# A change to a kernel

A Trainium2 kernel in raw Bass for eight cores. Each change is traced through the code before it is run; then its result is given, and at the end why.

## The inputs

From the reference program:

~~~python
kernel_name = 'mk_conv_seq_d2_conv_nhwc256_r4_4aea4e'
~~~

The reference program's inputs, by name, type and shape, before any split over the cores:

~~~text
x: float32 [32, 56, 56, 64]
L0_conv_kernel: float32 [3, 3, 64]
L1_conv_afno_w1: float32 [2, 16, 4, 32]
L1_conv_afno_b1: float32 [2, 16, 32]
L1_conv_afno_w2: float32 [2, 16, 32, 4]
L1_conv_afno_b2: float32 [2, 16, 4]
L1_conv_wq: float32 [64, 64]
L1_conv_bq: float32 [64]
L1_conv_wk: float32 [64, 64]
L1_conv_bk: float32 [64]
L1_conv_wv: float32 [64, 64]
L1_conv_bv: float32 [64]
L1_conv_lnk_g: float32 [8, 8]
L1_conv_lnk_b: float32 [8, 8]
L1_conv_lnv_g: float32 [8, 8]
L1_conv_lnv_b: float32 [8, 8]
L1_conv_wo: float32 [64, 64]
L1_conv_bo: float32 [64]
L1_conv_w_up: float32 [512, 64]
L1_conv_b_up: float32 [512]
L1_conv_w_down: float32 [64, 512]
L1_conv_b_down: float32 [64]
L1_conv_n1_g: float32 [64]
L1_conv_n1_b: float32 [64]
L1_conv_n2_g: float32 [64]
L1_conv_n2_b: float32 [64]
L1_conv_n3_g: float32 [64]
L1_conv_n3_b: float32 [64]
~~~

## The kernel

This version passes the check below. Parts that the changes do not touch are left out, as marked.

~~~python
from contextlib import ExitStack
import numpy as np
import concourse.bass as bass
import concourse.mybir as mybir
F32 = mybir.dt.float32
F32R = mybir.dt.float32r
ALU = mybir.AluOpType
ACT = mybir.ActivationFunctionType
AX_X = mybir.AxisListType.X
B, H, W, C = 32, 56, 56, 64
CORES = 8
BC = B // CORES
PAIRS = BC // 2
TOK = H * W
KW = W // 2 + 1
FREQ = KW * H
NB, EXP, HEADS = 16, 8, 8
BS, DH = C // NB, C // HEADS
HID = BS * EXP
RELU_DVE = [(5, 6, 7)] + [(0, 3, 6)] * 7
FF = C * EXP
EPS, LAM = 1e-5, 0.01
P = 128
BANK = 512
T2 = 2 * W
NT = H // 2
CH = 8 * W
NCH = TOK // CH
# ... lines 29 to 37 stand in the diff
KV_AHEAD, KV_LAG = 6, 6
LN1_FROM = NCH - 2
XT_BANKS = (0, 1)
DOWN_BANKS = (7, 6, 7, 6, 7, 1, 0)
# ... lines 42 to 45 left out
NEXT_DVE = NCH - 2
# ... lines 47 to 53 left out
def constants():
    def angle(a, b, n):
        return 2 * np.pi * ((np.outer(a, b)) % n) / n
    k_w, k_h, pos = np.arange(KW), np.arange(H), np.arange(W)
    eye2 = np.eye(2)
    a = angle(pos, k_w, W)
    one = np.stack([np.cos(a), -np.sin(a)], -1) / np.sqrt(W)
    dft_w = np.einsum("ab,wkr->awbkr", eye2, one).reshape(T2, DW)
    a = angle(pos, k_h, H)
    dft_h = np.empty((H, 2, 2, H))
    dft_h[:, 0, 0], dft_h[:, 0, 1] = np.cos(a), -np.sin(a)
    dft_h[:, 1, 0], dft_h[:, 1, 1] = np.sin(a), np.cos(a)
    dft_h = (dft_h / np.sqrt(H)).reshape(2 * H, 2 * H)
    a = angle(k_h, pos, H)
    parts = [np.stack([np.cos(a), np.sin(a)], -1), np.stack([-np.sin(a), np.cos(a)], -1)]
    idft_h = [np.einsum("ab,khr->akbhr", eye2, q / np.sqrt(H)).reshape(2 * H, 4 * H) for q in parts]
    a = angle(k_w, pos, W)
    twice = np.where((k_w == 0) | (k_w == W // 2), 1.0, 2.0)[:, None]
# ... lines 72 to 77 stand in the diff
    def sum_to_first(n):
        rest, first = np.eye(n), np.zeros((n, n))
        rest[0, 1:], rest[0, 0], first[:, 0] = -1, 0, 1
        return rest, first
    head_rest, head_first = (np.kron(np.eye(P // DH), m) for m in sum_to_first(DH))
    image_rest, image_first = (np.kron(np.eye(2), m) for m in sum_to_first(C))
# ... lines 84 to 90 stand in the diff
def laid_out(w):
    f = np.float32
    out = {}
    def pair_col(v):
        return np.tile(np.asarray(v).reshape(C), 2).reshape(P, 1)
    def pair_diag(m):
        z = np.zeros((P, P), f)
        z[:C, :C] = m
        z[C:, C:] = m
        return z
    k = np.asarray(w["L0_conv_kernel"])
# ... lines 102 to 118 stand in the diff
    names = ["n1_g", "n1_b", "n2_g", "n2_b", "n3_g", "n3_b", "bq", "bk", "bv", "bo", "lnv_g", "lnv_b", "b_down"]
    out["w_cols"] = np.concatenate([pair_col(w["L1_conv_" + n]) for n in names], 1)
    for n in ("wq", "wk", "wv", "wo"):
        m = np.asarray(w["L1_conv_" + n])
# ... lines 123 to 126 left out
    for n in ("lnk_g", "lnk_b"):
        out["r_" + n] = np.broadcast_to(np.tile(np.asarray(w["L1_conv_" + n]).reshape(C), 2), (P, P))
    w_up, w_down = np.asarray(w["L1_conv_w_up"]), np.asarray(w["L1_conv_w_down"])
    out["w_up"] = np.tile(w_up.T, (2, 1))
    out["b_up"] = np.asarray(w["L1_conv_b_up"]).reshape(UC, P).T
    out["w_down"] = w_down.T.reshape(UC, P, C).transpose(1, 0, 2).reshape(P, UC * C)
    out["w_n3_b0"] = np.concatenate([np.asarray(w["L1_conv_n3_b"]), np.zeros(C, f)]).reshape(P, 1)
    return {n: np.ascontiguousarray(v, dtype=f) for n, v in out.items()}
# ... lines 135 to 141 stand in the diff
def packed(arrays):
    joined, places = {}, {}
    for group, names in GROUPS.items():
        at, parts = 0, []
        for n in names:
            a = arrays[n]
            parts.append(np.concatenate([a, np.zeros((P - a.shape[0], a.shape[1]), a.dtype)]))
            places[n] = (group, at, a.shape)
            at += a.shape[1]
        joined[group] = np.ascontiguousarray(np.concatenate(parts, 1))
    assert sorted(places) == sorted(arrays)
    return joined, places
def build(nc, x, out, groups, places):
    ctx = ExitStack()
    with ctx:
        def sb(name, shape, dt=F32):
            return ctx.enter_context(nc.sbuf_tensor(name, shape, dt))
        stored = ctx.enter_context(nc.semaphore("stored"))
        sems = []
        def sem(name):
            s = ctx.enter_context(nc.semaphore(name))
            sems.append(s)
            return s
        big = sb("big", [P, 2 * 2 * UC * CH])
        used = groups["prep"].shape[1]
        group_sb = {"first": sb("first_w", list(groups["first"].shape)), "kept": sb("kept_w", list(groups["kept"].shape)),
                    "prep": big[:, 0:used]}
        wt = {n: group_sb[group][0:shape[0], at:at + shape[1]] for n, (group, at, shape) in places.items()}
# ... lines 170 to 176 stand in the diff
        kv_w = sb("kv_w", [P, 2 * P])
        wo_v, wq_g, gc = sb("wo_v", [P, P]), sb("wq_g", [P, P]), sb("gc", [P, P])
        cb0, qb = sb("cb0", [P, 1]), sb("qb", [P, 1])
        y_b = sb("y_b", [P, 1])
        kvb_col = sb("kvb_col", [P, 2])
        up_b = sb("up_b", [P, UC])
        clip_lo, clip_hi = sb("clip_lo", [P, 1]), sb("clip_hi", [P, 1])
        dc_b, dc_s = sb("dc_b", [P, 1]), sb("dc_s", [P, 1])
        xin = sb("xin", [P, TOK])
        x1 = sb("x1", [P, TOK])
        flat = sb("flat", [P, H * ZW])
        zw = flat[:, :].rearrange("p (k h r) -> p k h r", h=H, r=2)
        x3 = flat[:, 0:TOK]
        tk = sb("tk", [P, 2 * KP * P])
# ... lines 191 to 201 stand in the diff
        m_hid = big
        kc = big[:, 0, 0:7, :].rearrange("p a b -> p (a b)")[:, 0:6 * BANK].rearrange(
            "p (n c) -> p n c", c=BANK)
        kv_sq = big[:, 1, 0:5, :].rearrange("p a b -> p (a b)")[:, 0:4 * BANK].rearrange(
            "p (n c) -> p n c", c=BANK)
        vhat = sb("vhat", [P, 3, 2, P])
        khat = sb("khat", [P, 3, 2, P + 2])
        sx = sb("sx", [P, 2 * FREQ])
        spec = sx[:, :].rearrange("p (b f) -> p b f", b=2)
        vw = sx[:, :].rearrange("p (h k r) -> p h k r", h=H, r=2)
        sq = sb("sq", [P, 2, BANK])
        clip = sq
        ln_sum, ln_std, ln_rstd = (sb("ln_" + n, [P, NT * 2]) for n in ("sum", "std", "rstd"))
        kv_sum, kv_std = (sb("kv_" + n, [P, 2, BANK // DH]) for n in ("sum", "std"))
        tap_p = sb("tap_p", [P, (NCH - NEXT_DVE) * CH])
        kv_rstd = sb("kv_rstd", [P, 4, BANK // DH])
        eps = sb("eps", [P, 1])
        kv_masked, kvt = sb("kv_masked", [P, P]), sb("kvt", [P, P])
        t1 = sb("t1", [P, P])
        mix = sb("mix", [P, P])
        ps = ctx.enter_context(nc.psum_tensor("ps", [P, 8, BANK], F32))
        first_in, top_in, low_in, prep_in, kept_in = (
            sem(n) for n in ("first_in", "top_in", "low_in", "prep_in", "kept_in"))
        diag_out, conv_mm, conv_act, tap_out, conv_pool = (
            sem(n) for n in ("diag_out", "conv_mm", "conv_act", "tap_out", "conv_pool"))
        eps_set, w_mm, w_act, w_sel, w_sign, w_fold_mm = (
            sem(n) for n in ("eps_set", "w_mm", "w_act", "w_sel", "w_sign", "w_fold_mm"))
        ones_out = sem("ones_out")
# ... lines 230 to 240 stand in the diff
            sem(n) for n in ("st_mm", "st_act", "st_dve", "ih_mm", "v_out", "vt_mm", "vt_act", "vt_dve", "iw_mm", "x2_out"))
        ln2_mm, ln2_sq, ln2_sum, ln2_std, ln2_rstd, ln2_out, x3_mm, x3_out = (
            sem(n) for n in ("ln2_mm", "ln2_sq", "ln2_sum", "ln2_std", "ln2_rstd", "ln2_out", "x3_mm", "x3_out"))
        kv_mm, kc_out, kv_sqd, kv_summed, kv_stdd, kv_rstdd, k_hat, kv_acc = (
            sem(n) for n in ("kv_mm", "kc_out", "kv_sqd", "kv_summed", "kv_stdd", "kv_rstdd", "k_hat", "kv_acc"))
        kvt_ready, kv_chain, t1_mm, t1_out, mix_mm, mix_ready = (
            sem(n) for n in ("kvt_ready", "kv_chain", "t1_mm", "t1_out", "mix_mm", "mix_ready"))
        x4_mm, ln3_sq, ln3_sum, ln3_std, ln3_rstd, ln3_out = (
            sem(n) for n in ("x4_mm", "ln3_sq", "ln3_sum", "ln3_std", "ln3_rstd", "ln3_out"))
        ut_mm, hi_out, lo_out, up_mm, gelu_out, down_mm, res_out, o_out = (
            sem(n) for n in ("ut_mm", "hi_out", "lo_out", "up_mm", "gelu_out", "down_mm", "res_out", "o_out"))
        all_sems = range(sems[0].num, sems[-1].num + 1)
        assert len(all_sems) == len(sems)
        def bank(b, n, parts=P):
            return ps[0:parts, b, 0:n]
        def quarter(n):
            k, m = QUARTERS[n]
# ... lines 258 to 267 stand in the diff
                eng.wait_ge(v_dve, on_dve)
            else:
                eng.wait_ge(v_pool, t + 1 - on_dve)
        def norm_values(eng, t, done):
            src, by = head_tiles(t, 1)
            eng.tensor_tensor(vhat[0:T2, t % 3, :, :].rearrange("p s (h d) -> p s h d", d=DH)[:, :, :, 1:],
                              src[:, :, :, 1:], by.broadcast_to([T2, 2, P // DH, DH - 1]), ALU.mult)\
               .then_inc(done, 1)
        def head_tiles(t, which):
            src = kc[0:T2, t % 6, :].rearrange("p (s v h d) -> p s v h d", s=2, v=2, d=DH)[:, :, which]
            by = kv_rstd[0:T2, t % 4, :].rearrange("p (s v h) -> p s v h", s=2, v=2)[:, :, which]
            return src, by.unsqueeze(3)
        def st_copy(k):
            rows, o = min(T2, FREQ - k * T2), (k % 2) * 2 * P
            dst = tk_part[0:rows, k, :, :].rearrange("p r (g c) -> p g r c", c=16)
            src = ps[0:rows, ST_BANKS[k // 2], o:o + 2 * P].rearrange("p (g r c) -> p g r c", r=2, c=16)
            return dst, src
        def wait_relu(eng, job):
            step, c = divmod(job, HC)
            on_dve = sum(len(chunks) for chunks in RELU_DVE[:step]) + sum(d <= c for d in RELU_DVE[step])
            if c in RELU_DVE[step]:
                eng.wait_ge(relu_dve, on_dve)
            else:
                eng.wait_ge(relu_act, job + 1 - on_dve)
        def wait_shared(eng, even, odd, job):
            if job % 2 == 0:
                eng.wait_ge(even, job // 2 + 1)
            else:
                eng.wait_ge(odd, job // 2 + 1)
        def tap_area(t, row, n):
# ... lines 298 to 300 left out
            rows = xin[:, :].rearrange("p (h w) -> p h w", w=W)
# ... lines 302 to 305 left out
        def tap_regions(i, row, n):
            (r0, r1, c0, c1), src = tap_area(taps_from(row)[i], row, n)
            to, image = (a[:, :].rearrange("p (h w) -> p h w", w=W)[:, r0:r1, c0:c1] for a in (x1, xin))
# ... lines 309 to 316 left out
        def conv_tap(dve, i, row, n):
            to, before, src = tap_regions(i, row, n)
            dve.scalar_tensor_tensor(to, src, tap_weight(i, row), before, ALU.mult, ALU.add).then_inc(conv_done, 1)
# ... lines 320 to 322 left out
        def deviations(act, first, last, done):
            at = slice(first * 8, last * 8)
            act.activation(ln_std[0:T2, at], ln_sum[0:T2, at], ACT.Sqrt, bias=eps[0:T2, :]).then_inc(done, 1)
# ... lines 326 to 348 left out
        def ln1_squares_sum(dve, g):
            dve.wait_ge(ln1_sq, g + 1)
            dve.tensor_copy(tk[0:T2, g * BANK:(g + 1) * BANK], bank(NEXT_BANKS[g % 2], BANK, T2)).then_inc(ln1_out, 1)
# ... lines 352 to 358 left out
        def row_transform(pe, g):
            pe.wait_ge(x_norm, g + 1)
            if g >= 5:
                pe.wait_ge(dw_out, g - 4)
# ... lines 363 to 365 left out
            mm.then_inc(dw_mm, 1)
        def row_transform_copy(act, g):
            act.wait_ge(dw_mm, g + 1)
            act.activation(zw[:, :, 8 * g:8 * g + 8, :].rearrange("p k h r -> p h k r"),
                           bank(DW_BANKS[g % 5], 4 * DW).rearrange("p (h k r) -> p h k r", h=8, r=2), ACT.Copy,
                           scale=col["n1_g"]).then_inc(dw_out, 1)
        TOP_ROWS = 32
        X_PARTS = ((0, TOP_ROWS, top_in), (TOP_ROWS, H - TOP_ROWS, low_in))
        PE_ROWS = ((0, 8), (8, 4))
        DVE_ROWS = ((12, 16), (28, 12))
        POOL_ROWS = ((40, 8), (48, 8))
# ... lines 377 to 379 left out
        def wait_conv(eng, blk):
            for done, pieces, each in ((conv_act, PE_ROWS, 1), (conv_done, DVE_ROWS, len(TAPS)), (conv_pool, POOL_ROWS, len(TAPS))):
                last = [i for i, (row, n) in enumerate(pieces) if row < 8 * blk + 8 and row + n > 8 * blk]
                if last:
                    eng.wait_ge(done, each * (last[-1] + 1))
        def product_place(job):
            return parts[:, (job % PRODUCTS) * CH:(job % PRODUCTS + 1) * CH]
        with nc.Block() as block:
            @block.sync
            def _(sp):
                sp.dma_start(group_sb["first"][:, :], groups["first"]).then_inc(first_in, 16)
                for row, n, arrived in X_PARTS:
                    at = slice(row * W, (row + n) * W)
                    sp.dma_start(xin[:, at], x[0, :, at]).then_inc(arrived, 16)
                sp.dma_start(group_sb["prep"][:, :], groups["prep"]).then_inc(prep_in, 16)
                sp.dma_start(group_sb["kept"][:, :], groups["kept"]).then_inc(kept_in, 16)
            @block.gpsimd
            def _(pool):
# ... lines 398 to 401 left out
                pool.tensor_tensor(y_b[:, :], col["b_down"], col["n3_b"], ALU.add)
                pool.tensor_scalar(dc_b[:, :], col["n1_b"], float(np.sqrt(W)), None, ALU.mult)
                pool.tensor_scalar(dc_s[:, :], col["n1_b"], float(np.sqrt(TOK)), None, ALU.mult)
                for i, (row, n) in enumerate(POOL_ROWS):
                    for t in range(len(TAPS)):
                        job = i * len(TAPS) + t
                        pool.wait_ge(tap_out, job + 1)
                        if t:
# ... lines 410 to 417 stand in the diff
                pool.tensor_scalar(clip_hi[:, :], wt["b_l2"][:, :], -1.0, LAM, ALU.mult, ALU.add)
                for n in ("r_lnk_g", "r_lnk_b"):
                    pool.tensor_tensor(wt[n][:, :], wt[n][:, :], wt["k_head_mask"][:, :], ALU.mult)
            @block.tensor
            def _(pe):
                def conv_rows(i):
                    row, n = PE_ROWS[i]
                    pe.wait_ge(top_in, 16)
                    o = bank(CONV_BANKS[i], n * W).rearrange("p (h w) -> p h w", w=W)
                    pe.matmul(o, eye[:, :], xin[:, row * W:(row + n) * W].rearrange("p (h w) -> p h w", w=W),
                              start=True, stop=False)
                    for t in range(len(TAPS)):
                        (r0, r1, c0, c1), src = tap_area(t, row, n)
                        mm = pe.matmul(o[:, r0 - row:r1 - row, c0:c1], diag[:, t * P:(t + 1) * P], src,
# ... lines 432 to 442 left out
                def rows_dft(i):
                    pe.wait_ge(x_norm, i + 1)
                    if i >= 2:
                        pe.wait_ge(dw_out, i - 1)
# ... lines 447 to 449 left out
                    mm.then_inc(dw_mm, 1)
# ... lines 451 to 461 left out
                def folded_weights():
# ... lines 463 to 471 left out
                    pe.matmul(ps[:, 2, 0:P], wt["w_wqT"][:, :], rest_g[:, :], start=True, stop=True).then_inc(w_fold_mm, 1)
# ... lines 473 to 491 left out
            def _(act):
# ... lines 493 to 495 left out
                for t in range(len(TAPS)):
                    act.activation(diag[:, t * P:(t + 1) * P], eye[:, :], ACT.Copy, scale=wt["w_conv"][:, t:t + 1])\
                        .then_inc(diag_out, 1)
                def tap_products(i, taps):
                    row, n = POOL_ROWS[i]
                    for t in taps:
# ... lines 502 to 504 left out
                        _, _, src = tap_regions(t, row, n)
                        act.activation(tap_product(t, row, n, product_place(job)), src, ACT.Copy,
                                       scale=tap_weight(t, row)).then_inc(tap_out, 1)
                def conv_copy(i):
                    row, n = PE_ROWS[i]
                    act.wait_ge(conv_mm, i + 1)
                    act.activation(x1[:, row * W:(row + n) * W], bank(CONV_BANKS[i], n * W), ACT.Copy).then_inc(conv_act, 1)
                def square(i):
# ... lines 513 to 515 left out
                    act.activation(sq[0:T2, i % 2, :], bank(LN1_BANKS[i % 4], BANK, T2), ACT.Square, scale=C ** -0.5)\
# ... lines 517 to 519 left out
                    deviations(act, LN1_ORDER[i], LN1_ORDER[i] + 1, ln1_std)
                def spectrum_copy(i):
                    act.wait_ge(dw_mm, i + 1)
                    h = 8 * LN1_ORDER[i]
# ... lines 524 to 541 stand in the diff
                    minus = wt["w_l2"][64:128, :].rearrange("p (c o m) -> p c o m", o=2, m=16)[:, :, 0, :]
                    act.activation(minus, minus, ACT.Copy, scale=-1.0)
                def weight_scales():
                    act.wait_ge(prep_in, 16)
                    act.activation(rest_g[:, :], wt["k_image_rest"][:, :], ACT.Copy, scale=col["n2_g"])
                    act.activation(v_fix[:, :], wt["k_head_rest"][:, :], ACT.Copy, scale=col["lnv_g"])
                    act.activation(v_first[:, :], wt["k_head_first"][:, :], ACT.Copy, scale=col["lnv_b"])
                    act.activation(cb0[:, :], col["bo"], ACT.Identity, bias=col["n2_b"]).then_inc(w_act, 1)
                    act.wait_ge(w_act, 1)
                    act.activation(o_sel[:, :], wt["k_image_first"][:, :], ACT.Copy, scale=cb0[:, :])
                def weight_copies():
                    act.wait_ge(w_mm, 1)
                    for n, name in enumerate(("bk", "bv")):
                        act.activation(kvb_col[:, n:n + 1], ps[:, 2, 3 * P + n:3 * P + n + 1], ACT.Identity, bias=col[name])\
                            .then_inc(w_act, 1)
                    act.activation(kv_c[:, :], ps[:, 2, 0:2 * P], ACT.Copy)
                    act.activation(wo_c[:, :], ps[:, 2, 2 * P:3 * P], ACT.Copy)
                    act.wait_ge(w_act, 3)
                    for n, chosen in enumerate((k_sel, v_sel)):
                        act.activation(chosen[:, :], wt["k_image_first"][:, :], ACT.Copy, scale=kvb_col[:, n:n + 1])\
                            .then_inc(w_sel, 1)
                def bias_copies():
                    act.activation(qb[:, :], ps[:, 2, 3 * P + 2:3 * P + 3], ACT.Identity, bias=col["bq"])
                    act.wait_ge(kept_in, 16)
                    for u in range(UC):
                        cp = act.activation(up_b[:, u:u + 1], ps[:, 2, 3 * P + 3 + u:3 * P + 4 + u], ACT.Identity,
                                            bias=wt["b_up"][:, u:u + 1])
                    cp.then_inc(w_sel, 1)
                def folded_copies():
                    act.wait_ge(w_fold_mm, 1)
                    act.activation(kv_w[:, :], ps[:, 3, 0:2 * P], ACT.Copy)
                    act.activation(gc[:, :], ps[:, 3, 2 * P:3 * P], ACT.Copy)
                    act.activation(wo_v[:, :], ps[:, 3, 3 * P:4 * P], ACT.Copy)
                act.wait_ge(low_in, 16)
                tap_products(0, range(len(TAPS)))
# ... lines 577 to 591 stand in the diff
                deviation(2)
                up_high()
                spectrum_copy(0)
# ... lines 595 to 613 left out
            def _(dve):
# ... lines 615 to 622 left out
                def norm(i):
                    blk = LN1_ORDER[i]
# ... lines 625 to 654 left out
                dve.scalar_tensor_tensor(wq_g[:, :], wt["k_image_first"][:, :], qb[:, :], ps[:, 2, 0:P], ALU.mult, ALU.add)
        nc.all_engine_barrier(sems_to_clear=all_sems)
        gk, bk = wt["r_lnk_g"], wt["r_lnk_b"]
        for pair in range(PAIRS):
            final = pair == PAIRS - 1
            with nc.Block() as block:
                @block.sync
# ... lines 662 to 676 stand in the diff
                        sp.dma_start(out[pair, :, at], ostage[:, at]).then_inc(stored, 16)
                @block.tensor
                def _(pe):
                    for g, (first, n) in enumerate(KW_JOBS):
                        for i, k in enumerate(range(first, first + n)):
                            mm = pe.transpose(ps[0:T2, g, i * P:(i + 1) * P], flat[:, k * T2:(k + 1) * T2], eye[:, :])
                        mm.then_inc(zt_mm, 1)
                    for g, (first, n) in enumerate(KW_JOBS):
                        wait_shared(pe, zt_act, zt_dve, g)
                        for i, k in enumerate(range(first, first + n)):
                            mm = pe.matmul(ps[:, g, i * T2:(i + 1) * T2], tk_tile[0:T2, k, :],
                                           wt["k_dft_h"][:, :], start=True, stop=True)
                        mm.then_inc(dh_mm, 1)
# ... lines 690 to 724 stand in the diff
                        if g < 6:
                            job = len(STEPS) * HC - 6 + g
                            wait_relu(pe, job)
                            last = min(max(2 * k + 1 for k in st_pairs(g)), KW - 1)
                            pe.wait_ge(spec_out, max(i + 1 for i, (n, _) in enumerate(STEPS) if QUARTERS[n][0] <= last))
                        else:
                            pe.wait_ge(spec_out, len(STEPS))
                        for k in st_pairs(g):
                            n = min(T2, FREQ - k * T2)
                            for b in range(2):
                                o = ((k % 2) * 2 + b) * P
                                mm = pe.transpose(ps[0:n, ST_BANKS[g], o:o + P], spec[:, b, k * T2:k * T2 + n], eye[:, :])
                        mm.then_inc(st_mm, 1)
                    for step in range(len(STEPS) + 1):
                        if step < len(STEPS):
                            layer1(step)
                        if step == len(STEPS):
# ... lines 742 to 747 left out
                    for g in range(8):
                        wait_shared(pe, st_act, st_dve, g)
                        for k in st_pairs(g):
                            n = min(T2, FREQ - k * T2)
# ... lines 752 to 809 left out
                    pe.matmul(bank(0, P), kvt[:, :], wo_v[:, :], start=True, stop=True).then_inc(t1_mm, 1)
                    pe.wait_ge(t1_out, 1)
                    pe.matmul(bank(1, P), wq_g[:, :], t1[:, :], start=True, stop=True).then_inc(mix_mm, 1)
# ... lines 813 to 842 left out
                    def down(c, u):
# ... lines 844 to 850 left out
                        for b in range(2):
                            mm = pe.matmul(ps[b * C:(b + 1) * C, DOWN_BANKS[c], 0:CH],
                                           wt["w_down"][:, u * C:(u + 1) * C], m_hid[:, c % 2, 2 * u + b, :],
# ... lines 854 to 874 left out
                @block.scalar
                def _(act):
                    for g in range(0, 8, 2):
                        first, n = KW_JOBS[g]
# ... lines 879 to 897 stand in the diff
                            act.wait_ge(l2_mm, step - 1)
                        for c in (c for c in range(HC) if c not in RELU_DVE[step]):
# ... lines 900 to 906 stand in the diff
                            cp = act.activation(*st_copy(k), ACT.Copy)
                        cp.then_inc(st_act, 1)
                    for g in range(0, NT // 4, 2):
                        act.wait_ge(vt_mm, g + 1)
                        act.activation(tk[0:DW, g * BANK:(g + 1) * BANK], bank(g, BANK, DW), ACT.Copy).then_inc(vt_act, 1)
                    def kv_square(t):
# ... lines 913 to 915 left out
                        act.activation(kv_sq[0:T2, t % 4, :], bank(t % 6, BANK, T2), ACT.Square, scale=DH ** -0.5)\
                            .then_inc(kv_sqd, 1)
                    def kv_copy(t):
# ... lines 919 to 921 left out
                        act.activation(kc[0:T2, t % 6, :], bank(t % 6, BANK, T2), ACT.Copy).then_inc(kc_out, 1)
                    def kv_deviation(t):
# ... lines 924 to 926 left out
                        act.activation(kv_std[0:T2, t % 2, :], kv_sum[0:T2, t % 2, :], ACT.Sqrt, bias=eps[0:T2, :])\
                            .then_inc(kv_stdd, 1)
                    for t in range(NT // 4 + 3):
                        if t < NT // 4:
# ... lines 931 to 933 left out
                            act.activation(sq[0:T2, t % 2, :], bank(t, BANK, T2), ACT.Square, scale=C ** -0.5).then_inc(ln2_sq, 1)
# ... lines 935 to 937 left out
                        if t >= 3:
                            g = t - 3
                            act.wait_ge(x3_mm, g + 1)
                            act.activation(x3[:, g * CH:(g + 1) * CH], bank(g, CH), ACT.Copy).then_inc(x3_out, 1)
# ... lines 942 to 952 left out
                    def ln3_square(g):
# ... lines 954 to 956 left out
                        act.activation(sq[0:T2, g % 2, :], bank(g, BANK, T2), ACT.Square, scale=C ** -0.5).then_inc(ln3_sq, 1)
                    def high_parts(c):
# ... lines 959 to 961 left out
                        for b in range(2):
                            rows = slice(b * C, (b + 1) * C)
                            cp = act.activation(u_mov[rows, c % 2, b, :], ps[rows, XT_BANKS[c % 2], 0:CH], ACT.Copy)
                        cp.then_inc(hi_out, 1)
                    def residual(c):
# ... lines 967 to 969 left out
                        act.activation(ostage[:, c * CH:(c + 1) * CH], bank(XT_BANKS[c % 2], CH), ACT.Identity,
                                       bias=y_b[:, :], scale=col["n3_g"]).then_inc(res_out, 1)
# ... lines 972 to 979 left out
                    for c in range(NCH):
                        if c >= 2:
                            act.wait_ge(down_mm, c - 1)
                        for j in range(2 * UC):
                            job = c * 2 * UC + j
                            act.wait_ge(up_mm, job + 1)
                            act.activation(m_hid[:, c % 2, j, :], bank(UP_BANKS[job], CH), ACT.Gelu,
                                           bias=up_b[:, j // 2:j // 2 + 1]).then_inc(gelu_out, 1)
# ... lines 988 to 1000 left out
                def _(dve):
                    for g in range(1, 8, 2):
                        first, n = KW_JOBS[g]
                        dve.wait_ge(zt_mm, g + 1)
                        dve.tensor_copy(tk_tile[0:T2, first:first + n, :],
# ... lines 1006 to 1028 stand in the diff
                        if step < len(STEPS):
                            cols = QUARTERS[STEPS[step][0]][1] * H
                            if step >= 2:
                                dve.wait_ge(l2_mm, step - 1)
# ... lines 1033 to 1040 stand in the diff
                            src = bank(6 + (step - 1) % 2, cols)
                            dve.wait_ge(l2_mm, step)
                            dve.tensor_scalar(clip[:, step % 2, 0:cols], src, clip_lo[:, :], clip_hi[:, :],
                                              ALU.max, ALU.min).then_inc(clip_out, 1)
                            dve.wait_ge(clip_out, step)
                            dve.tensor_tensor(spec[:, b, quarter(n)], src, clip[:, step % 2, 0:cols],
                                              ALU.subtract).then_inc(spec_out, 1)
# ... lines 1048 to 1052 left out
                    dve.wait_ge(zw_ready, 1)
                    for g in range(8):
                        n = min(4, KW - 4 * g)
                        rows = vw[:, :, 4 * g:4 * g + n, :].rearrange("p h k r -> p k h r")
                        dve.wait_ge(ih_mm, g + 1)
                        dve.tensor_tensor(rows, bank(ST_BANKS[g], n * T2).rearrange("p (k h r) -> p k h r", h=H, r=2),
                                          zw[:, 4 * g:4 * g + n, :, :], ALU.add).then_inc(v_out, 1)
                    for g in range(1, NT // 4, 2):
                        dve.wait_ge(vt_mm, g + 1)
                        dve.tensor_copy(tk[0:DW, g * BANK:(g + 1) * BANK], bank(g, BANK, DW)).then_inc(vt_dve, 1)
# ... lines 1063 to 1081 left out
                    for t in range(NT // 4 + 3):
                        if t < NT // 4:
                            at = slice(t * CH, (t + 1) * CH)
                            dve.wait_ge(iw_mm, t + 1)
                            dve.tensor_tensor(x1[:, at], bank(t, CH), x1[:, at], ALU.add).then_inc(x2_out, 1)
# ... lines 1087 to 1110 left out
                    dve.tensor_tensor(kv_masked[:, :], bank(6, P), gk[:, :], ALU.mult).then_inc(kv_chain, 1)
                    dve.wait_ge(kv_chain, 1)
                    dve.scalar_tensor_tensor(kvt[:, :], bk[:, :], ps[:, 6, P:P + 1], kv_masked[:, :],
                                             ALU.mult, ALU.add).then_inc(kvt_ready, 1)
                    dve.wait_ge(t1_mm, 1)
                    dve.tensor_copy(t1[:, :], bank(0, P)).then_inc(t1_out, 1)
                    dve.wait_ge(mix_mm, 1)
                    dve.tensor_tensor(mix[:, :], bank(1, P), gc[:, :], ALU.add).then_inc(mix_ready, 1)
# ... lines 1119 to 1130 left out
                    def low_parts(c):
# ... lines 1132 to 1134 left out
                        for b in range(2):
                            rows, other = slice(b * C, (b + 1) * C), slice((1 - b) * C, (2 - b) * C)
# ... lines 1137 to 1139 left out
                    def output(c):
# ... lines 1141 to 1143 left out
                        dve.tensor_tensor(ostage[:, at], bank(DOWN_BANKS[c], CH), ostage[:, at], ALU.add).then_inc(o_out, 1)
# ... lines 1145 to 1177 left out
                        inverses(dve, 0, NT // 4, ln1_rstd)
                        dve.wait_ge(ln1_rstd, 1)
                        for g in range(NT // 4):
                            ln1_norm(dve, g)
# ... lines 1182 to 1192 stand in the diff
                            .then_inc(ones_out, 1)
                    for t in range(KV_JOBS):
                        pool.wait_ge(kv_rstdd, t + 1)
                        pool.wait_ge(kc_out, t + 1)
                        if t >= 3:
                            pool.wait_ge(kv_acc, t - 2)
                        src, by = head_tiles(t, 0)
                        pool.tensor_tensor(khat[0:T2, t % 3, :, 0:P].rearrange("p s (h d) -> p s h d", d=DH), src,
# ... lines 1201 to 1203 left out
                    if not final:
                        rows = (8 * NEXT_DVE, H - 8 * NEXT_DVE)
                        pool.wait_ge(x_in, 16)
                        pool.wait_ge(ln2_mm, NT // 4)
                        for t in range(len(TAPS)):
                            to, before, src = tap_regions(t, *rows)
                            product = tap_product(t, *rows, tap_p[:, :])
                            if t:
                                pool.wait_ge(conv_pool, t)
                            pool.tensor_scalar(product, src, tap_weight(t, rows[0]), None, ALU.mult).then_inc(tap_out, 1)
                            pool.wait_ge(tap_out, t + 1)
                            pool.tensor_tensor(to, before, product, ALU.add).then_inc(conv_pool, 1)
            nc.all_engine_barrier(sems_to_clear=all_sems)
        with nc.Block() as block:
            @block.sync
            def _(sp):
                sp.wait_ge(stored, 16 * PAIRS * len(STORES))
# ... lines 1221 to 1235 left out
~~~

## The check

Each version is built for the chip and then run in the instruction-level simulator with its race detector on. The run must end, and the outputs must be finite and agree with the reference within bounds. A version can fail by a data race, a semaphore race, a deadlock, NaN or inf, wrong values, a read of memory that it has not written, or a refusal by the build. The simulator fills memory that was never written with NaN and refuses most reads of bytes that still belong to an earlier tile.

## Change 1, to the kernel above

~~~diff
--- before.py
+++ after.py
@@ -29,9 +29,10 @@
 QUARTERS = [(0, 7), (7, 7), (14, 7), (21, 8)]
 KW_JOBS = [j for k, n in QUARTERS for j in ((k, 4), (k + 4, n - 4))]
 assert sum(n for _, n in QUARTERS) == KW
-STEPS = [(0, 0), (0, 1), (1, 0), (2, 0), (3, 0), (1, 1), (2, 1), (3, 1)]
-MOVES = [(0, 1, 1, 4), (0, 2, 3, 8), (1, 1, 3, 8)]
+STEPS = [(n, b) for n in range(len(QUARTERS)) for b in range(2)]
 HC = 2 * NB * HID // P
+ROW_TILES = P // 32
+CHUNK_OF = [2 * (j % ROW_TILES) + j // ROW_TILES for j in range(HC)]
 ST_BANKS = [(len(STEPS) * HC + g) % 6 for g in range(6)] + [6, 7]
 UC = FF // P
 KV_JOBS = NT // 2
@@ -72,6 +73,7 @@
     sin = np.sin(a) * (twice == 2)
     one = np.stack([twice * np.cos(a), -twice * sin], 1) / np.sqrt(W)
     idft_w = np.einsum("ab,krw->akrbw", eye2, one).reshape(DW, T2)
+    sign = np.tile([[1.0], [-1.0]], (C, 1))
     same_image = np.kron(np.eye(2), np.ones((C, C)))
     centre = np.eye(P) - same_image / C
     same_head = np.kron(np.eye(P // DH), np.ones((DH, DH)))
@@ -84,7 +86,7 @@
     out = dict(
         k_dft_w=dft_w, k_dft_h=dft_h, k_idft_re=idft_h[0], k_idft_im=idft_h[1], k_idft_w=idft_w,
         k_centre=centre, k_centre_head=np.eye(P) - same_head / DH,
-        k_head_mask=same_head / TOK, k_eye=np.eye(P),
+        k_head_mask=same_head / TOK, k_eye=np.eye(P), k_sign=sign,
         k_head_rest=head_rest, k_head_first=head_first, k_image_rest=image_rest, k_image_first=image_first,
     )
     return {n: np.ascontiguousarray(v, dtype=np.float32) for n, v in out.items()}
@@ -102,17 +104,17 @@
     out["w_conv"] = np.concatenate([pair_col(k[dy, dx]) for dy, dx in TAPS], 1)
     w1, w2 = np.asarray(w["L1_conv_afno_w1"]), np.asarray(w["L1_conv_afno_w2"])
     b1, b2 = np.asarray(w["L1_conv_afno_b1"]), np.asarray(w["L1_conv_afno_b2"])
-    l1 = np.zeros((2, 2, C // 2, HC, 2, 2, HID), f)
+    l1 = np.zeros((C, 2, 2, 2, 2, HID), f)
     l2 = np.zeros((2, 2, HID, HC, 2, 16), f)
     for n in range(NB):
-        c, blk, half = n // 2, n % 2, n // (NB // 2)
-        rows = slice(n * BS - half * (C // 2), (n + 1) * BS - half * (C // 2))
+        c, blk = n // 2, n % 2
+        rows = slice(n * BS, (n + 1) * BS)
         cols = slice(n * BS - (c // 2) * 16, (n + 1) * BS - (c // 2) * 16)
         for ri in range(2):
             for oi in range(2):
-                l1[:, ri, rows, c, oi, blk] = w1[ri ^ oi, n]
+                l1[rows, ri, c % 2, oi, blk] = w1[ri ^ oi, n]
                 l2[ri, blk, :, c, oi, cols] = w2[ri ^ oi, n]
-    out["w_l1"] = l1.reshape(P, HC * P)
+    out["w_l1"] = l1.reshape(P, 2 * P)
     out["w_l2"] = l2.reshape(P, HC * 32)
     out["b_l1"] = b1.reshape(2, HC, 2, HID).transpose(0, 2, 3, 1).reshape(P, HC)
     out["b_l2"] = b2.reshape(2, 4, 16).transpose(1, 0, 2).reshape(P, 1)
@@ -135,7 +137,7 @@
 GROUPS = {
     "first": ("k_eye", "w_conv", "w_cols", "k_centre", "k_dft_w"),
     "prep": ("k_head_rest", "k_head_first", "k_image_rest", "k_image_first", "k_centre_head", "w_wk", "w_wv", "w_wo",
-             "w_wkT", "w_wvT", "w_wqT", "w_n3_b0", "w_l1", "w_up"),
+             "w_wkT", "w_wvT", "w_wqT", "w_n3_b0", "k_sign", "w_l1", "w_up"),
     "kept": ("k_dft_h", "k_idft_re", "k_idft_im", "k_idft_w", "k_head_mask", "w_l2", "b_l1", "b_l2", "r_lnk_g", "r_lnk_b",
              "b_up", "w_down"),
 }
@@ -170,7 +172,7 @@
         eye = wt["k_eye"]
         v_fix, v_first, wo_c, rest_g, k_sel, v_sel, o_sel = (big[:, used + n * P:used + (n + 1) * P] for n in range(7))
         kv_c, up_g = big[:, used + 7 * P:used + 9 * P], big[:, used + 9 * P:used + 9 * P + FF]
-        l1_hi, l1_lo = sb("l1_hi", [P, HC * P], F32R), sb("l1_lo", [P, HC * P], F32R)
+        l1_w = sb("l1_w", [P, 2 * P])
         up_hi, up_lo = sb("up_hi", [P, FF], F32R), sb("up_lo", [P, FF], F32R)
         col = {n: wt["w_cols"][:, i:i + 1] for i, n in enumerate(
             ["n1_g", "n1_b", "n2_g", "n2_b", "n3_g", "n3_b", "bq", "bk", "bv", "bo", "lnv_g", "lnv_b", "b_down"])}
@@ -191,11 +193,11 @@
         tk_tile = tk[:, :].rearrange("p (t c) -> p t c", c=P)
         tk_part = tk[:, :].rearrange("p (k r c) -> p k r c", k=KP, c=P)
         parts = sb("parts", [P, 4 * FREQ])
-        f_hi, f_lo = (parts[:, n * 2 * FREQ:(n + 1) * 2 * FREQ].bitcast(F32R) for n in range(2))
+        f_sb = parts[:, 0:2 * FREQ]
+        f_mov = parts[:, 2 * FREQ:4 * FREQ].rearrange("p (b f) -> p b f", f=FREQ)
         ostage = sb("ostage", [P, TOK])
         diag = ostage[:, 0:len(TAPS) * P]
-        mov = sb("mov", [P, 4 * FREQ], F32R)
-        f_mov = mov[:, :].rearrange("p (q f) -> p q f", f=FREQ)
+        mov = sb("mov", [P, 4 * CH], F32R)
         u_mov = mov[:, 0:4 * CH].rearrange("p (n b t) -> p n b t", b=2, t=CH)
         big = big[:, :].rearrange("p (n u t) -> p n u t", n=2, t=CH)
         f_hid = big
@@ -230,11 +232,10 @@
         x_in, conv_done = sem("x_in"), sem("conv_done")
         ln1_mm, ln1_out, ln1_sq, ln1_sum, ln1_std, ln1_rstd, x_norm = (
             sem(n) for n in ("ln1_mm", "ln1_out", "ln1_sq", "ln1_sum", "ln1_std", "ln1_rstd", "x_norm"))
-        dw_mm, dw_out, dc_in, zw_ready, zt_mm, zt_act, zt_dve, dh_mm, fh_out, fl_out = (
-            sem(n) for n in ("dw_mm", "dw_out", "dc_in", "zw_ready", "zt_mm", "zt_act", "zt_dve", "dh_mm", "fh_out", "fl_out"))
+        dw_mm, dw_out, dc_in, zw_ready, zt_mm, zt_act, zt_dve, dh_mm, f_act, f_dve = (
+            sem(n) for n in ("dw_mm", "dw_out", "dc_in", "zw_ready", "zt_mm", "zt_act", "zt_dve", "dh_mm", "f_act", "f_dve"))
         v_dve, v_pool = sem("v_dve"), sem("v_pool")
-        fh_moved, fl_moved = ([sem(f"{n}_moved{b}") for b in range(2)] for n in ("fh", "fl"))
-        m_in = [sem(f"m_in{n}") for n in range(len(MOVES))]
+        m_in = [sem(f"m_in{n}") for n in range(len(QUARTERS))]
         l1_mm, relu_act, relu_dve, l2_mm, clip_out, spec_out = (
             sem(n) for n in ("l1_mm", "relu_act", "relu_dve", "l2_mm", "clip_out", "spec_out"))
         st_mm, st_act, st_dve, ih_mm, v_out, vt_mm, vt_act, vt_dve, iw_mm, x2_out = (
@@ -258,10 +259,12 @@
             return slice(k * H, (k + m) * H)
         def st_pairs(g):
             return range(2 * g, min(2 * g + 2, KP))
-        def moved(b, half, part, ri, f, cols):
-            row, ch = part * 64 + ri * 32, b * C + half * 32
-            return (f_mov[row:row + 32, 2 * b + half, cols],
-                    f[ch:ch + 32, ri * FREQ + cols.start:ri * FREQ + cols.stop])
+        def moved(b, ri, cols):
+            return f_mov[ri:P:2, b, cols], f_sb[b * C:(b + 1) * C, ri * FREQ + cols.start:ri * FREQ + cols.stop]
+        def frequencies(g):
+            first, n = KW_JOBS[g]
+            return (f_sb.rearrange("p (r k h) -> p k r h", r=2, h=H)[:, first:first + n],
+                    bank(g, n * T2).rearrange("p (k r h) -> p k r h", r=2, h=H))
         def wait_values(eng, t):
             on_dve = sum(job <= t for job in VALUES_DVE)
             if t in VALUES_DVE:
@@ -410,8 +413,7 @@
                             pool.wait_ge(conv_pool, job)
                         to, before, _ = tap_regions(t, row, n)
                         pool.tensor_tensor(to, before, tap_product(t, row, n, product_place(job)), ALU.add).then_inc(conv_pool, 1)
-                pool.wait_ge(w_sign, 4)
-                pool.tensor_tensor(l1_lo[:, :], wt["w_l1"][:, :], l1_hi[:, :], ALU.subtract)
+                pool.wait_ge(w_sign, 2)
                 pool.tensor_tensor(up_lo[:, :], up_g[:, :], up_hi[:, :], ALU.subtract)
                 pool.wait_ge(kept_in, 16)
                 pool.tensor_scalar(clip_lo[:, :], wt["b_l2"][:, :], -1.0, -LAM, ALU.mult, ALU.add)
@@ -524,18 +526,14 @@
                     act.activation(zw[:, :, h:h + 8, :].rearrange("p k h r -> p h k r"),
                                    bank(ROW_BANKS[i % 2], 4 * DW).rearrange("p (h k r) -> p h k r", h=8, r=2), ACT.Copy,
                                    scale=col["n1_g"]).then_inc(dw_out, 1)
-                def weight_sign(part):
-                    q = (32, 96)[part]
-                    minus = wt["w_l1"][q:q + 32, :].rearrange("p (c o m) -> p c o m", o=2, m=C)[:, :, 0, :]
+                def layer1_sign(oi):
+                    dst, src = (a[:, :].rearrange("p (c o m) -> p c o m", o=2, m=C)[:, :, oi, :] for a in (l1_w, wt["w_l1"]))
                     act.wait_ge(prep_in, 16)
-                    act.activation(minus, minus, ACT.Copy, scale=-1.0).then_inc(w_sign, 1)
+                    act.activation(dst, src, ACT.Copy, scale=1.0 if oi else wt["k_sign"][:, :])
                 def up_scale():
                     act.activation(up_g[:, :], wt["w_up"][:, :], ACT.Copy, scale=col["n3_g"]).then_inc(w_sign, 1)
-                def layer1_high():
-                    act.wait_ge(w_sign, 2)
-                    act.activation(l1_hi[:, :], wt["w_l1"][:, :], ACT.Copy)
                 def up_high():
-                    act.wait_ge(w_sign, 3)
+                    act.wait_ge(w_sign, 1)
                     act.activation(up_hi[:, :], up_g[:, :], ACT.Copy).then_inc(w_sign, 1)
                 def layer2_sign():
                     act.wait_ge(kept_in, 16)
@@ -577,15 +575,14 @@
                 tap_products(1, range(3))
                 conv_copy(0)
                 tap_products(1, range(3, 6))
-                weight_sign(0)
+                layer1_sign(0)
                 conv_copy(1)
-                weight_sign(1)
+                layer1_sign(1)
                 square(0)
                 up_scale()
                 square(1)
                 deviation(0)
                 square(2)
-                layer1_high()
                 deviation(1)
                 tap_products(1, range(6, len(TAPS)))
                 square(3)
@@ -662,15 +659,12 @@
                 def _(sp):
                     if not final:
                         sp.dma_start(xin[:, :], x[pair + 1, :, :]).then_inc(x_in, 16)
-                    for i, (b, first, last, jobs) in enumerate(MOVES):
-                        sp.wait_ge(fh_out, jobs)
-                        sp.wait_ge(fl_out, jobs)
-                        cols = slice(quarter(first).start, quarter(last).stop)
-                        for half in range(2):
-                            for part, f in enumerate((f_hi, f_lo)):
-                                for ri in range(2):
-                                    dst, src = moved(b, half, part, ri, f, cols)
-                                    sp.dma_start(dst.bitcast(F32), src.bitcast(F32)).then_inc(m_in[i], 16)
+                    for n in range(len(QUARTERS)):
+                        sp.wait_ge(f_act, n + 1)
+                        sp.wait_ge(f_dve, n + 1)
+                        for b in range(2):
+                            for ri in range(2):
+                                sp.dma_start(*moved(b, ri, quarter(n))).then_inc(m_in[n], 16)
                     for c, n in STORES:
                         at = slice(c * CH, (c + n) * CH)
                         sp.wait_ge(o_out, c + n)
@@ -690,35 +684,32 @@
                     def layer1(step):
                         n, b = STEPS[step]
                         cols = QUARTERS[n][1] * H
-                        if n == 0:
-                            pe.wait_ge(fh_moved[b], 4)
-                            pe.wait_ge(fl_moved[b], 4)
-                        for i, (image, first, _, _) in enumerate(MOVES):
-                            if (b, n) == (image, first):
-                                pe.wait_ge(m_in[i], 128)
-                        for c in range(HC):
-                            job = step * HC + c
+                        if b == 0:
+                            pe.wait_ge(m_in[n], 64)
+                        for j in range(HC):
+                            job = step * HC + j
                             if job < 6:
-                                pe.wait_ge(fl_out, job + 1)
+                                wait_shared(pe, f_act, f_dve, job)
                             else:
                                 wait_relu(pe, job - 6)
-                            m = f_mov[:, 2 * b + c // 4, quarter(n)]
-                            pe.matmul(bank(job % 6, cols), l1_hi[:, c * P:(c + 1) * P], m, start=True, stop=False)
-                            pe.matmul(bank(job % 6, cols), l1_lo[:, c * P:(c + 1) * P], m, start=False, stop=True)\
-                              .then_inc(l1_mm, 1)
+                            sub, g = divmod(j, ROW_TILES)
+                            rows = slice(32 * g, 32 * g + 32)
+                            pe.matmul(bank(job % 6, cols), l1_w[rows, sub * P:(sub + 1) * P], f_mov[rows, b, quarter(n)],
+                                      start=True, stop=True).then_inc(l1_mm, 1)
                     def layer2(step):
                         cols = QUARTERS[STEPS[step][0]][1] * H
-                        wait_relu(pe, (step + 1) * HC - 1)
-                        wait_relu(pe, (step + 1) * HC - 2)
                         if step < 2:
-                            pe.wait_ge(fl_out, 7 + step)
+                            wait_shared(pe, f_act, f_dve, 6 + step)
                         else:
                             pe.wait_ge(spec_out, step - 1)
                         for odd in range(2):
-                            for q in range(4):
-                                c = 2 * q + odd
+                            for last in (2, 3):
+                                wait_relu(pe, step * HC + odd * ROW_TILES + last)
+                            for q in range(ROW_TILES):
+                                j = odd * ROW_TILES + q
+                                c = CHUNK_OF[j]
                                 mm = pe.matmul(ps[32 * q:32 * q + 32, 6 + step % 2, 0:cols],
-                                               wt["w_l2"][:, c * 32:(c + 1) * 32], f_hid[:, step % 2, c, 0:cols],
+                                               wt["w_l2"][:, c * 32:(c + 1) * 32], f_hid[:, step % 2, j, 0:cols],
                                                start=(odd == 0), stop=(odd == 1))
                         mm.then_inc(l2_mm, 1)
                     def spectrum_transposes(g):
@@ -879,19 +870,11 @@
                         act.wait_ge(zt_mm, g + 1)
                         act.activation(tk_tile[0:T2, first:first + n, :],
                                        bank(g, n * P, T2).rearrange("p (k c) -> p k c", c=P), ACT.Copy).then_inc(zt_act, 1)
-                    for g, (first, n) in enumerate(KW_JOBS):
-                        hi = f_hi[:, :].rearrange("p (r k h) -> p k r h", r=2, h=H)[:, first:first + n]
+                    for g in range(0, 8, 2):
                         act.wait_ge(dh_mm, g + 1)
                         if g == 0:
                             act.wait_ge(dc_in, 1)
-                        act.activation(hi, bank(g, n * T2).rearrange("p (k r h) -> p k r h", r=2, h=H),
-                                       ACT.Copy).then_inc(fh_out, 1)
-                        if g == 1:
-                            act.wait_ge(fh_out, 2)
-                            for half in range(2):
-                                for ri in range(2):
-                                    dst, src = moved(0, half, 0, ri, f_hi, quarter(0))
-                                    act.activation(dst, src, ACT.Copy).then_inc(fh_moved[0], 1)
+                        act.activation(*frequencies(g), ACT.Copy).then_inc(f_act, 1)
                     for step in range(len(STEPS)):
                         cols = QUARTERS[STEPS[step][0]][1] * H
                         if step >= 2:
@@ -900,7 +883,7 @@
                             job = step * HC + c
                             act.wait_ge(l1_mm, job + 1)
                             act.activation(f_hid[:, step % 2, c, 0:cols], bank(job % 6, cols), ACT.Relu,
-                                           bias=wt["b_l1"][:, c:c + 1]).then_inc(relu_act, 1)
+                                           bias=wt["b_l1"][:, CHUNK_OF[c]:CHUNK_OF[c] + 1]).then_inc(relu_act, 1)
                     for g in range(0, 8, 2):
                         act.wait_ge(st_mm, g + 1)
                         for k in st_pairs(g):
@@ -1006,23 +989,9 @@
                                         bank(g, n * P, T2).rearrange("p (k c) -> p k c", c=P)).then_inc(zt_dve, 1)
                     dve.wait_ge(dh_mm, 1)
                     dve.tensor_scalar(ps[:, 0, 0:1], ps[:, 0, 0:1], dc_s[:, :], None, ALU.add).then_inc(dc_in, 1)
-                    for g, (first, n) in enumerate(KW_JOBS):
-                        hi, lo = (f[:, :].rearrange("p (r k h) -> p k r h", r=2, h=H)[:, first:first + n]
-                                  for f in (f_hi, f_lo))
-                        dve.wait_ge(fh_out, g + 1)
-                        dve.tensor_tensor(lo, bank(g, n * T2).rearrange("p (k r h) -> p k r h", r=2, h=H), hi,
-                                          ALU.subtract).then_inc(fl_out, 1)
-                        if g == 1:
-                            dve.wait_ge(fl_out, 2)
-                            for half in range(2):
-                                for ri in range(2):
-                                    dst, src = moved(0, half, 1, ri, f_lo, quarter(0))
-                                    dve.tensor_copy(dst, src).then_inc(fl_moved[0], 1)
-                        if g == 3:
-                            for half in range(2):
-                                for ri in range(2):
-                                    dst, src = moved(1, half, 0, ri, f_hi, quarter(0))
-                                    dve.tensor_copy(dst, src).then_inc(fh_moved[1], 1)
+                    for g in range(1, 8, 2):
+                        dve.wait_ge(dh_mm, g + 1)
+                        dve.tensor_copy(*frequencies(g)).then_inc(f_dve, 1)
                     dve.wait_ge(zt_mm, 1)
                     dve.tensor_scalar(zw[:, 0, :, 0], zw[:, 0, :, 0], dc_b[:, :], None, ALU.add).then_inc(zw_ready, 1)
                     for step in range(len(STEPS) + 1):
@@ -1033,8 +1002,9 @@
                             for c in RELU_DVE[step]:
                                 job = step * HC + c
                                 dve.wait_ge(l1_mm, job + 1)
-                                dve.tensor_scalar(f_hid[:, step % 2, c, 0:cols], bank(job % 6, cols), wt["b_l1"][:, c:c + 1],
-                                                  0.0, ALU.add, ALU.max).then_inc(relu_dve, 1)
+                                dve.tensor_scalar(f_hid[:, step % 2, c, 0:cols], bank(job % 6, cols),
+                                                  wt["b_l1"][:, CHUNK_OF[c]:CHUNK_OF[c] + 1], 0.0, ALU.add, ALU.max)\
+                                   .then_inc(relu_dve, 1)
                         if step >= 1:
                             n, b = STEPS[step - 1]
                             cols = QUARTERS[n][1] * H
@@ -1182,11 +1152,6 @@
                     output(NCH - 1)
                 @block.gpsimd
                 def _(pool):
-                    pool.wait_ge(fl_out, 2)
-                    for half in range(2):
-                        for ri in range(2):
-                            dst, src = moved(1, half, 1, ri, f_lo, quarter(0))
-                            pool.tensor_copy(dst, src).then_inc(fl_moved[1], 1)
                     for t in range(NT // 4):
                         pool.wait_ge(iw_mm, t + 1)
                         pool.memset(tk[0:T2, t * BANK:(t + 1) * BANK].rearrange("p (n c) -> p n c", c=C)[:, :, 0:1], 1.0)\
~~~

### Trace

1. Hunks in order.
- `STEPS` becomes (0,0),(0,1),(1,0)…(3,1). `MOVES` goes; `ROW_TILES`=4 and `CHUNK_OF` arrive.
- `k_sign` is added to the constants and to group "prep".
- `w_l1` shrinks to [128,256], rows (channel, ri).
- `l1_hi/l1_lo` become `l1_w`. `f_sb` and `f_mov` both lie in `parts`; `mov` shrinks to 4*CH.
- Semaphores `f_act`, `f_dve` and four `m_in` replace `fh_*`/`fl_*`.
- `moved` is rewritten and `frequencies` arrives. `w_sign` counts drop.
- The sync DMAs, PE `layer1`/`layer2`, the ACT and DVE copies and the bias columns change; a Pool copy block goes.

2. Sizes. BS=4, HID=32, HC=2*16*32/128=8. `CHUNK_OF` = [0,2,4,6,1,3,5,7]. `l1` has C*2=128 rows and 2*2*2*32=256 columns, matching `reshape(P, 2 * P)`. FREQ=29*56=1624, so `f_sb` is columns 0..3247 of `parts` and `f_mov` is 3248..6495, exactly its 4*FREQ. SBUF use falls: `mov` loses 4*1624-1792 floats and `l1` loses 2048-256. "prep" is narrower by 767 columns, so the scratch slices after `used` move down inside `big`.

3. Do rows of weights meet rows of data? `moved` sends channel c, part ri, to partition 2c+ri (`f_mov[ri:P:2, b, cols]`, 64 partitions for ri=0 and for ri=1). The weights use `l1[rows, ri, …]`, also partition 2c+ri. Row group g holds partitions 32g..32g+31, channels 16g..16g+15, blocks n=4g..4g+3, chunks 2g and 2g+1. Column half `sub` holds c%2. For j=5: sub=1, g=1, chunk 3, and `CHUNK_OF[5]`=3. In column half 1, blocks 4 and 5 belong to c=2 and are zero there, while blocks 6 and 7 are filled. The mapping agrees.

4. Sign. The real output (oi=0) needs minus on ri=1. `sign` is tiled [1,-1], giving -1 on odd partitions, and it scales only oi=0; oi=1 is copied with 1.0. The view (c 2, o 2, m 64) fits 256 columns, m being blk*32+HID. Both halves of `l1_w` are written before `nc.all_engine_barrier`, ahead of PE's first read. `k_sign` is a [P,1] SBUF scale and arrives under `prep_in`, which `layer1_sign` waits for.

5. `w_sign`: `up_scale` makes 1, `up_high` waits 1 and makes 2, Pool waits 2. The printed call order is `up_scale()` and later `up_high()`. No other printed wait uses it; the left-out lines are not judged. Pool's remaining subtraction reads `up_g` and `up_hi`, both complete at 2, since `up_high` itself waited for the scale.

6. Frequency copies. KW_JOBS are (0,4),(4,3),(7,4),(11,3),(14,4),(18,3),(21,4),(25,4). ACT takes the even g and DVE the odd. Quarter n needs jobs 2n and 2n+1; `sp.wait_ge(f_act, n + 1)` and `f_dve, n + 1` cover them, for n=0 at 1,1 and for n=3 at 4,4. Both shapes are [P,n,2,56]. Does ACT read bank 0 while DVE adds `dc_s` there? `act.wait_ge(dc_in, 1)` orders that. DVE itself waited `dh_mm` 1, so PE has left bank 0.

7. DMA waits. Each `m_in[n]` gets four DMAs, 64 in all. PE waits 64 at b==0, the first step of each quarter, and b==1 follows in program order. Only the full total is awaited, so partial increments cannot satisfy it. Destination quarters are disjoint from those PE reads, and later frequency writes touch other columns of `f_sb` than those being moved. The setup products also use `parts`, but lie before the barrier. The partition step of 2 occurs on a DMA operand only, and sits in dim 0.

8. PSUM in `layer1`. Jobs 0..5 write banks 0..5 after `wait_shared(pe, f_act, f_dve, job)`: job 0 needs f_act≥1, job 3 needs f_dve≥2, job 5 needs f_dve≥3. These are the frequency copies that read those banks. Could two row tiles collide in one bank, the hazard the Trainium skill's PSUM page names? Neighbouring jobs use different banks; the same bank recurs six jobs later, and `wait_relu(pe, job - 6)` means that the earlier output was written and read. Job 6 (bank 0, g=2) waits for relu 0. Operands start at 0/32/64/96 on both sides, with 392 or 448 columns, inside one bank.

9. Banks 6 and 7. `layer2(0)` waits f_act≥4 (g=6) and `layer2(1)` waits f_dve≥4 (g=7). From step 2, `spec_out` ≥ step-1 frees the bank: step 2 needs 1. Good.

10. Does `layer2` see all hidden chunks? For step≥1, DVE has 0,3,6. Odd=0 waits c=2 (ACT, covering 1,2) and c=3 (DVE, covering 0,3). Odd=1 waits c=6 (DVE) and c=7 (ACT, covering 4,5,7). At step 0 DVE has 5,6,7: odd=0 gives relu_act≥4, and odd=1 waits c=6 and c=7, both DVE. Is chunk 4, written by ACT, uncovered? The loop prints `layer1(step)` first. If `layer2(0)` follows `layer1(1)`, job 10 has already waited `wait_relu(4)`, which is relu_act≥5. The `layer2` call is in left-out lines, but its need for `spec_out` step-1 and the extra trip `len(STEPS) + 1` match `layer2(step - 1)` after `layer1(step)`. Under that order it closes.

11. Hidden slots. Relu of step 2 waits l2_mm≥1, attached to the last matmul of `layer2(0)`; PE completes in order. `w_l2` column c=2q+odd equals `CHUNK_OF[odd*4+q]`, and the bias uses the same chunk on both engines.

12. New `STEPS` against the transposes. The `spec_out` demand for g=0..5 was 2,6,6,7,7,8 and becomes 2,4,4,6,6,8, never larger, so no new cycle arises. DVE's spectrum writes take n,b from `STEPS[step - 1]`, consistently.

13. Removed Pool and DVE blocks. Their waits guarded the moved copies and DVE's subtraction into `f_lo`. Pool now starts with `iw_mm`, which nothing in the spectrum phase needs. `zw` column 0 is still changed after `zt_mm` 1, when its transpose has read it. Startup chain: PE waits m_in[0], sync waits f_act/f_dve, and those wait only on `dh_mm` and `dc_in`, all issued earlier. No cycle.

14. Forecast: a pass. The riskiest access is PE's row-tiled read of `f_mov` with four concurrent tiles; `pe.wait_ge(m_in[n], 64)` and `wait_relu(pe, job - 6)` close it. What remains open is the unseen call order for chunk 4 and unseen users of `parts` or `w_sign`.

Verdict before the run: it passes the check (chance of passing: 83 in 100).

### Result

The version passed the check. It also gave the right result on a Trainium2 chip.

## Why change 1 passed

A near version deadlocked:

~~~text
DeadlockException: Deadlock detected!
simulate(): machine quiescent with 47 timeline(s) still parked — deadlock:
  core 0 I-113: parked on SemWait { wait: SyncWait { sync_type: semaphore, id: 115, ant_name: Some("w_sign"), wait_mode: sem_ge_imm, wait_value: Some(2), wait_reg: None }, receive_overhead_ns: 35 }
  core 0 I-198: parked on SemWait { wait: SyncWait { sync_type: semaphore, id: 128, ant_name: Some("dw_out"), wait_mode: sem_ge_imm, wait_value: Some(1), wait_reg: None }, receive_overhead_ns: 29 }
[cut]
~~~

From that version to this one:

~~~diff
--- before.py
+++ after.py
@@ -534,5 +534,5 @@
                     act.activation(up_g[:, :], wt["w_up"][:, :], ACT.Copy, scale=col["n3_g"]).then_inc(w_sign, 1)
                 def up_high():
-                    act.wait_ge(w_sign, 3)
+                    act.wait_ge(w_sign, 1)
                     act.activation(up_hi[:, :], up_g[:, :], ACT.Copy).then_inc(w_sign, 1)
                 def layer2_sign():
~~~

The easiest place to break is the recount of `w_sign`. The removed `weight_sign` added two increments, before `up_scale` and `up_high` added one each, so the old waits were 3 in `up_high` and 4 on Pool. `layer1_sign` adds none. Now `up_scale` makes 1, `act.wait_ge(w_sign, 1)` passes, `up_high` makes 2, and `pool.wait_ge(w_sign, 2)` passes before Pool subtracts `up_hi` from `up_g`. The rule comes from the code: an engine cannot get past a wait for a count above what other engines and its own earlier instructions supply.

The near version kept `act.wait_ge(w_sign, 3)`. Only one increment precedes it, and the second stands behind it on the same queue. The printed `I-113`, parked on `w_sign` at 2, matches Pool's wait. `I-198`, parked on `dw_out` at 1, is likely PE's `rows_dft(2)`, which waits `dw_out` at `i - 1`; `spectrum_copy(0)` comes after `up_high()` on ACT. ACT's own wait at 3 is not among the uncut lines.

The row-tiled matmuls hold by `wait_relu(pe, job - 6)`, and the moved frequencies by `pe.wait_ge(m_in[n], 64)`. Versions without these lines were not run.

The trace in hindsight. Step 5 decided it: it recounted `w_sign` as 1, wait 1, then 2, wait 2, and the near version's deadlock confirms that count as critical. Step 14 named the `f_mov` read as riskiest; no run tests that place alone. Steps 5, 10 and 14 left something on unprinted lines: other users of `w_sign`, the place of the `layer2` call that covers chunk 4, and other users of `parts`. The simulator pass shows no fault from them there, and the chip run gave the right result. The `spec_out` demands of step 12, 2,4,4,6,6,8 against 2,6,6,7,7,8, recount correctly.

To carry over. When a change removes instructions that increment a shared counting semaphore, recount every remaining wait on it in queue order, including waits on the engine that itself makes the later increments.
